# A change to a kernel

A Trainium2 kernel in raw Bass. Each change is traced through the code before it is run; then its result is given, and at the end why.

## The inputs

The reference program's inputs, by name, type and shape:

~~~text
x: float32 [32, 128, 256]
ctx_1024: float32 [32, 128, 256]
fside_1x16xSxS2_0: float32 [1, 16, 128, 128]
mask_BxS2_bk0: bool [32, 128]
g_xattn: float32 [1]
g_ffn: float32 [1]
L0_xattn_q_w: float32 [256, 256]
L0_xattn_q_b: float32 [256]
L0_xattn_k_w: float32 [256, 256]
L0_xattn_k_b: float32 [256]
L0_xattn_v_w: float32 [256, 256]
L0_xattn_v_b: float32 [256]
L0_xattn_o_w: float32 [256, 256]
L0_xattn_o_b: float32 [256]
L0_ffn_router_w: float32 [8, 256]
L0_ffn_expert_bias: float32 [8]
L0_ffn_w1: float32 [8, 512, 256]
L0_ffn_w3: float32 [8, 512, 256]
L0_ffn_w2: float32 [8, 256, 512]
L0_ffn_sw1: float32 [2, 512, 256]
L0_ffn_sw3: float32 [2, 512, 256]
L0_ffn_sw2: float32 [2, 256, 512]
~~~

## The kernel

This version passes the check below. Parts that the changes do not touch are left out, as marked.

~~~python
from contextlib import ExitStack
import concourse.bass as bass
from concourse import mybir
import numpy as np
ALU = mybir.AluOpType
ACT = mybir.ActivationFunctionType
AX = mybir.AxisListType
F32 = mybir.dt.float32
F16 = mybir.dt.float16
BF16 = mybir.dt.bfloat16
I32 = mybir.dt.int32
U8 = mybir.dt.uint8
P = 128
B, S, D = 32, 128, 256
NH, HD = 16, 16
E, NSH, HID = 8, 2, 512
C = D // P
KC = HID // P
# ... lines 19 to 34 stand in the diff
MASK_Q, MASK_K = 60000.0, -60000.0
MAX_CLAMP = 60000.0
ROW_MASK, ROW_MAX = 64, 96
MASK_Q_TWICE = float(np.array([MASK_Q, MASK_Q], np.float16).view(np.float32)[0])
def build(nc, x, ctxT, bias_q, bias_t, mask, g_att, g_ffn, attw, qkb, vb, ob,
          rw, eb, wall, out):
    es = ExitStack()
    with es:
        def sb(name, shape, dt):
            return es.enter_context(nc.sbuf_tensor(name, shape, dt))
        def sem(name):
            return es.enter_context(nc.semaphore(name))
        xs = sb("xs", [P, B, D], F32)
        stage = sb("stage", [P, 2, CHUNK], F32)
        ident = sb("ident", [P, P], F32)
# ... lines 50 to 52 left out
        zeros = sb("zeros", [P, D], F32)
        mean = sb("mean", [P, B], F32)
        rstd = sb("rstd", [P, B], F32)
        var_eps = sb("var_eps", [P, B], F32)
        std = sb("std", [P, B], F32)
        nmr = sb("nmr", [P, B], F32)
        gates = sb("gates", [P, 2], F32)
        graw = sb("graw", [P, 2], F32)
        rw_f = sb("rw_f", [P, C, E], F32)
        rwh = sb("rwh", [P, C, E], F16)
        rwl = sb("rwl", [P, C, E], F16)
        ebr = sb("ebr", [P, E], F32)
        WBYTES = NCHUNK * CHUNK * 4
# ... lines 66 to 69 left out
        def carve(shape, dt, size):
            n = size
            for k in shape:
                n *= k
            a = arena[:, cursor[0] // 2:(cursor[0] + n) // 2]
            cursor[0] += -(-n // 32) * 32
            assert cursor[0] <= ARENA, cursor[0]
            if dt != F16:
                a = a.bitcast(dt)
            if len(shape) > 1:
                names = "abcd"[:len(shape)]
                a = a.rearrange(f"p ({' '.join(names)}) -> p {' '.join(names)}",
                                **{m: k for m, k in zip(names, shape)})
            return a
        wparts = arena[:, 0:WBYTES // 2]
# ... lines 85 to 88 left out
        QS = [carve([NH, 2 * S], F16, 2) for _ in range(2)]
        KS = [carve([NH, 2 * S], F16, 2) for _ in range(2)]
# ... lines 91 to 114 left out
        awh = carve([4, C, D], F16, 2)
        awl = carve([4, C, D], F16, 2)
        qkbias = carve([4], F32, 4)
        vbr = carve([D], F32, 4)
        obr = carve([D], F32, 4)
# ... lines 120 to 135 stand in the diff
        iota_e = carve([E], F32, 4)
        iota_t = carve([SLOT_TILES], F32, 4)
        sm = carve([12, B], F32, 4)
# ... lines 139 to 145 stand in the diff
        pb = [es.enter_context(nc.psum_tensor(f"bank{i}", [P, 512], F32)) for i in range(8)]
        psT, psQ, psK, psC = pb[0], pb[1], pb[2], pb[3]
        psR = pb[6]
# ... lines 149 to 157 stand in the diff
        idents = sem("idents")
        stage_in = [sem("stage_in0"), sem("stage_in1")]
# ... lines 160 to 164 left out
        zero_out = sem("zero_out")
# ... lines 166 to 212 left out
        def words_high(a):
            return a.bitcast(BF16).rearrange("p (n two) -> p n two", two=2)[:, :, 1]
        def flat(a):
            return a.rearrange("p a b -> p (a b)")
# ... lines 217 to 225 left out
        def weight_parts(w):
            return (wparts[:, bass.ds(w * (2 * CHUNK), CHUNK)],
                    wparts[:, bass.ds(w * (2 * CHUNK) + CHUNK, CHUNK)])
        def lows(n):
            return (n if n <= 2 else 2 if n <= 4 else n - 2) if isinstance(n, int) else n - 2
        def act_high(act, k, slot, dst):
            act.wait_ge(stage_in[slot], k)
            nc.scalar.activation(dst, stage[:, slot, :], ACT.Copy).then_inc(stage_hi, 1)
        def pool_low(pool, n, slot, hi, lo):
            pool.wait_ge(stage_hi, n)
            nc.gpsimd.tensor_tensor(lo, stage[:, slot, :], hi, ALU.subtract).then_inc(stage_lo, 1)
        def pair_loop(eng, body):
# ... lines 238 to 242 left out
            body(NPAIR - 2, 0, NPAIR // 2 - 1)
            body(NPAIR - 1, 1, NPAIR // 2 - 1)
        def known(i):
            return isinstance(i, int)
        def before(i, n):
# ... lines 248 to 257 stand in the diff
        tr_mm = sem("tr_mm")
        th_ready = sem("th_ready")
        tl_ready = sem("tl_ready")
        router_mm = sem("router_mm")
        logit_ready = sem("logit_ready")
# ... lines 263 to 266 left out
        dve_passed = sem("dve_passed")
        pool_passed = sem("pool_passed")
# ... lines 269 to 275 stand in the diff
        hid_ready = sem("hid_ready")
        hlo_ready = sem("hlo_ready")
        y_mm = sem("y_mm")
        y_added = sem("y_added")
        y_copied = sem("y_copied")
        y_out = [sem("y_out0"), sem("y_out1")]
# ... lines 282 to 285 left out
        router_rows = sem("router_rows")
        LN_GROUPS = ((0, 8), (8, B - 8))
        def section(r):
# ... lines 289 to 300 stand in the diff
                n = (b - a) // 2
                body(a, 0, sect, prev, sect, 0)
                body(a + 1, 1, sect, sect, sect, 0)
                with eng.Fori(1, n - 1) as k:
# ... lines 305 to 309 left out
        def _(sp):
            def wait_stage_slot(n):
                sp.wait_ge(stage_hi, n - 1)
                sp.sem_inc(sp_passed, 1)
                sp.wait_ge(stage_lo, lows(n - 1))
            def load_stage(slot, src):
                sp.dma_start(stage[:, slot, :], src).then_inc(stage_in[slot], 16)
            xv = x.rearrange("b s d -> s b d")
            def load_x(q):
                sp.dma_start(xs[:, 8 * q:8 * q + 8, :], xv[:, 8 * q:8 * q + 8, :]).then_inc(x_in[q], 16)
            cv = ctxT.rearrange("(c p) t -> p c t", p=P)
            def load_ctx(i, p):
                sp.dma_start(cf[p].rearrange("p c b t -> p c (b t)"),
                             cv[:, :, bass.ds(i * (2 * S), 2 * S)]).then_inc(ctx_in[p], 16)
# ... lines 324 to 338 left out
            def stack(i, p):
# ... lines 340 to 347 left out
                row = m_scr[bass.ds(2 * i, 2), :].rearrange("b t -> (b t)").partition_broadcast(NH)
                sp.dma_start(KS[p][ROW_MASK:ROW_MASK + 1], row.unsqueeze(0)).then_inc(ks_in[p], 16)
            def max_row(i, p, b):
                sp.wait_ge(mrow_ready, 2 * i + b + 1)
                sp.dma_start(QS[p][ROW_MAX:ROW_MAX + 1, :, b * S:b * S + S], mrow[0:NH, b, :]).then_inc(m_in[b], 16)
# ... lines 353 to 359 left out
            sp.wait_ge(zeroed, 5)
            sp.wait_ge(const_rows, 2)
            sp.wait_ge(mask_out, 16)
# ... lines 363 to 367 left out
            def body(i, p, k):
                if upto(i, NPAIR - 3):
                    sp.wait_ge(ch_ready, i + 1)
                    sp.wait_ge(cl_ready, i + 1)
# ... lines 372 to 376 left out
                wait_stage_slot(FRONT + i)
                load_stage(p, wall[bass.ds(i, 1)].rearrange("a p n -> (a p) n"))
                if upto(i, NPAIR - 2):
                    max_row(i + 1, 1 - p, 0)
            pair_loop(sp, body)
# ... lines 382 to 393 stand in the diff
            def store_out(n, j):
# ... lines 395 to 403 stand in the diff
        def _(pool):
            nc.gpsimd.memset(ident[:, :], 0.0).then_inc(idents, 1)
            nc.gpsimd.memset(ident16[:, :], 0.0).then_inc(idents, 1)
            pool.wait_ge(idents, 2)
            nc.gpsimd.affine_select(out=ident[:, :], in_=ident[:, :], compare_op=ALU.not_equal, fill=1.0,
                                    base=0, pattern=[[-1, P]], channel_multiplier=1).then_inc(idents, 1)
            nc.gpsimd.affine_select(out=ident16[:, :], in_=ident16[:, :], compare_op=ALU.not_equal, fill=1.0,
                                    base=0, pattern=[[-1, P]], channel_multiplier=1).then_inc(idents, 1)
            for t in KS:
                nc.gpsimd.memset(flat(t), 1.0).then_inc(const_rows, 1)
# ... lines 414 to 416 left out
            def context_low(i, p):
# ... lines 418 to 420 left out
                nc.gpsimd.tensor_tensor(cl.rearrange("p c b t -> p (c b t)"), cf[p].rearrange("p c b t -> p (c b t)"),
                                        ch.rearrange("p c b t -> p (c b t)"), ALU.subtract).then_inc(cl_ready, 1)
            for k in range(FRONT + PRE_CHUNKS):
                hi, lo = front_parts(k) if k < FRONT else weight_parts(k - FRONT)
# ... lines 425 to 430 left out
            def add_output_bias(i):
                pool.wait_ge(xn_ready, 2 * i + 2)
                for b in range(2):
                    xb = xs[:, bass.ds(2 * i + b, 1), :].rearrange("p a d -> p (a d)")
                    nc.gpsimd.tensor_tensor(xb, xb, obr, ALU.add).then_inc(xb_ready, 1)
# ... lines 436 to 444 stand in the diff
                                        ALU.subtract).then_inc(prob_lo_pool, 1)
            add_output_bias(0)
            def body(i, p, k):
                if upto(i, NPAIR - 2):
# ... lines 449 to 451 left out
                if upto(i, NPAIR - 3):
                    context_low(i + 2, p)
                prob_low(i, 5)
# ... lines 455 to 465 stand in the diff
            nc.gpsimd.memset(ones, 1.0).then_inc(route_const, 1)
            nc.gpsimd.iota(iota_e, [[1, E]], base=0, channel_multiplier=0,
                           allow_small_or_imprecise_dtypes=True).then_inc(route_const, 1)
            nc.gpsimd.iota(iota_t, [[1, SLOT_TILES]], base=0, channel_multiplier=0,
                           allow_small_or_imprecise_dtypes=True).then_inc(route_const, 1)
            pool.wait_ge(route_const, 4)
# ... lines 472 to 478 stand in the diff
                nc.gpsimd.tensor_copy(slot_idx[p], slots[:, :, bass.ds(j, 1)].rearrange("p s a -> p (s a)"))\
                    .then_inc(idx_ready, 1)
                pool.wait_ge(idx_ready, n + 1)
                pool.sem_inc(pool_passed, 1)
            def scatter(j, p, used):
                pool.wait_ge(srow_made, j + 1)
                indices(j, j, p, scattered, used)
                for s in range(2):
                    nc.gpsimd.indirect_dma_start(
                        xslots, bass.IndirectOffsetOnAxis(ap=slot_idx[p][:, s:s + 1], axis=0),
                        srow[p], None).then_inc(scattered[p], 16)
# ... lines 490 to 515 stand in the diff
                for s in range(2):
                    nc.gpsimd.indirect_dma_start(
                        yg[p][:, s, :], None, yslots,
# ... lines 519 to 529 stand in the diff
                             (mrow_raw[0:B, :], mask), (qkbias, qkb),
                             (vbr, vb.partition_broadcast(P)), (obr, ob.partition_broadcast(P)),
                             (rw_f[:, :, :], rw.rearrange("(c p) e -> p c e", p=P)), (ebr[:, :], eb.partition_broadcast(P))):
                act.dma_start(dst, src).then_inc(const_in, 16)
            act.wait_ge(const_in, 16 * CONSTS)
            nc.scalar.activation(gates[:, :], graw[:, :], ACT.Tanh).then_inc(setup_act, 1)
            nc.scalar.activation(rwh[:, :, :], rw_f[:, :, :], ACT.Copy).then_inc(setup_act, 1)
            def context_high(i, p, k):
# ... lines 538 to 540 left out
                nc.scalar.activation(ch.rearrange("p c b t -> p (c b t)"), cf[p].rearrange("p c b t -> p (c b t)"),
                                     ACT.Copy).then_inc(ch_ready, 1)
            def xn_high(i):
# ... lines 544 to 546 left out
                nc.scalar.activation(xnh, psT[:, :].rearrange("p (b c t) -> p c b t", b=2, c=C),
                                     ACT.Copy).then_inc(xh_ready, 1)
            def proj_high(i, ps, parts, col, mm, sent, ready):
                act.wait_ge(mm, i + 1)
                if before(i, 1):
                    act.wait_ge(sent, 16 * i)
                for m in range(C):
                    nc.scalar.activation(parts[:, 0, m, :], ps[:, bass.ts(m, 2 * S)], ACT.Identity,
                                         bias=qkbias[:, col + m:col + m + 1]).then_inc(ready, 1)
# ... lines 556 to 578 left out
            def normalise(i, group):
# ... lines 580 to 582 left out
                for b in range(2):
                    nc.scalar.activation(xn[:, b, :], xs[:, bass.ds(2 * i + b, 1), :].rearrange("p a d -> p (a d)"),
                                         ACT.Identity, bias=nmr[:, bass.ds(2 * i + b, 1)],
                                         scale=rstd[:, bass.ds(2 * i + b, 1)]).then_inc(xn_ready, 1)
            for k in range(FRONT + PRE_CHUNKS):
                hi, lo = front_parts(k) if k < FRONT else weight_parts(k - FRONT)
# ... lines 589 to 605 left out
            def body(i, p, k):
                def exponentials(ns):
                    for n in ns:
# ... lines 609 to 611 left out
                        nc.scalar.activation(flat(prob[n % 4]), pb[6 + n % 2][:, :], ACT.Exp).then_inc(prob_ready, 1)
# ... lines 613 to 636 left out
            def split_high(r, p, sect=None):
                act.wait_ge(tr_mm, r + 1)
                if not (known(r) and r < 2):
                    if (sect or section(r - 2)) == "R":
# ... lines 641 to 686 stand in the diff
        def _(pe):
            mm = nc.tensor.matmul
            def transpose_xn(i):
# ... lines 690 to 694 left out
                for b in range(2):
                    for c in range(C):
                        k = b * C + c
                        last = nc.tensor.transpose(psT[:, bass.ts(k, P)], xn[:, b, bass.ts(c, P)], ident[:, :])
                last.then_inc(xt_mm, 1)
            def project_qk(ps, j, act_h, act_l, done):
                for m in range(C):
                    for c in range(C):
                        for w, a in ((awh, act_h), (awh, act_l), (awl, act_h)):
                            last = mm(ps[:, bass.ts(m, 2 * S)], w[:, j, c, bass.ts(m, P)],
# ... lines 705 to 707 left out
                last.then_inc(done, 1)
# ... lines 709 to 718 left out
            def project_v(i):
                pe.wait_ge(ql_ready, 2 * i + 2)
                for b in range(2):
# ... lines 722 to 724 left out
                    for c in range(C):
                        for a, w in ((ch, awh), (cl, awh), (ch, awl)):
                            last = mm(o, a[:, c, b, :], w[:, 2, c, :], start=False, stop=(c == C - 1 and w is awl))
                last.then_inc(v_mm, 1)
            def scores(i, p, b, k, half):
# ... lines 730 to 736 left out
                mm(bank[:, :], ident16[:, :], bq_f[:, bass.ts(k, 512)], start=True, stop=False,
                   skip_group_check=True)
                for h in range(QUAD):
                    last = mm(bank[:, bass.ts(h, S)], QS[p][0:ROW_MAX, QUAD * k + h, bass.ts(b, S)],
# ... lines 741 to 869 left out
            transpose_out(NPAIR - 1)
            project_out(NPAIR - 1)
            pe.wait_ge(x1_ready, B)
            def transpose_rows(r, p, sect, half):
# ... lines 874 to 936 stand in the diff
                if sect == "R":
                    pe.wait_ge(route, RANK_STEP)
                elif sect == "E":
                    pe.wait_ge(y_copied, r - 1 - RE)
                else:
                    pe.wait_ge(y_added, r - 1 - R1 if sect == "1" else r - 1 - R2 + HALF)
# ... lines 943 to 947 left out
            shared2 = 3 * 2 * CHUNK
            at_of = {}
            def body(r, p, sect, prev, nxt, k):
                if sect == "E" and p == 0:
                    if known(k) and k < 1:
                        pe.wait_ge(route, ROUTE_STEPS)
                        pe.sem_inc(pe_passed, 1)
# ... lines 955 to 986 stand in the diff
            V.memset(zeros[:, :], 0.0).then_inc(zeroed, 1)
            def clear_stack(p):
                V.memset(flat(QS[p]).bitcast(F32), 0.0).then_inc(zeroed, 1)
                dve.wait_ge(zeroed, 2 * p + 2)
                V.memset(flat(QS[p])[ROW_MASK:ROW_MASK + 1, :].bitcast(F32), MASK_Q_TWICE).then_inc(zeroed, 1)
            clear_stack(0)
            dve.wait_ge(const_in, 16 * CONSTS)
            V.tensor_scalar(mrow16[0:B, :], mrow_raw[0:B, :], MASK_K, None, ALU.mult).then_inc(setup_dve, 1)
            dve.wait_ge(stage_in[0], 16)
            V.tensor_scalar(stage[:, 0, 0:C * D], stage[:, 0, 0:C * D], HD ** -0.5, None, ALU.mult).then_inc(setup_dve, 1)
            V.tensor_scalar(qkbias[:, 0:C], qkbias[:, 0:C], HD ** -0.5, None, ALU.mult).then_inc(setup_dve, 1)
# ... lines 998 to 1003 left out
            def ln_variances(at, count):
# ... lines 1005 to 1011 left out
                V.tensor_scalar(var_eps[:, a], m2, 1.0 / D, EPS, ALU.mult, ALU.add).then_inc(ln_var, 1)
# ... lines 1013 to 1151 left out
            def row(j):
                return xs[:, bass.ds(j, 1), :].rearrange("p a d -> p (a d)")
            def make_rows(dst, j, made):
                V.tensor_scalar(dst, row(j), mean[:, bass.ds(j, 1)], rstd[:, bass.ds(j, 1)],
# ... lines 1156 to 1180 stand in the diff
                step[0] += 1
                ins.then_inc(route, 1)
                dve.wait_ge(route, step[0])
                return step[0]
            ie = iota_e.unsqueeze(1).to_broadcast([P, B, E])
# ... lines 1186 to 1208 left out
            while sh < B:
                V.tensor_copy(bb[:, 0:sh, :], a[:, 0:sh, :]).then_inc(route, 1)
                step[0] += 1
# ... lines 1212 to 1221 stand in the diff
            ca = cnt[:, 3]
            sh = 1
            while sh < E:
                V.tensor_copy(cb[:, 0:sh], ca[:, 0:sh]).then_inc(route, 1)
                step[0] += 1
                link(V.tensor_tensor(cb[:, sh:], ca[:, sh:], ca[:, 0:E - sh], ALU.add))
# ... lines 1228 to 1234 stand in the diff
                link(V.tensor_tensor(rt[:, 8], rt[:, 2 + k], a, ALU.mult))
                link(V.tensor_reduce(sm[:, 6 + k], rt[:, 8], AX.X, ALU.add))
                link(V.tensor_copy(slots[:, k, :], sm[:, 6 + k]))
            link(V.tensor_tensor(te_f, iota_t.unsqueeze(2).to_broadcast([P, SLOT_TILES, E]),
# ... lines 1239 to 1241 left out
            link(V.tensor_scalar(te_s, te_s, float(3 * 2 * CHUNK), None, ALU.mult))
            assert link(V.tensor_copy(te, te_s)) == ROUTE_STEPS
            dve.wait_ge(exp_ready, 1)
            link(V.tensor_scalar(sm[:, 8], sm[:, 5], 1.0, None, ALU.add))
# ... lines 1246 to 1255 stand in the diff
                                       op0=ALU.mult, op1=ALU.add).then_inc(comb_a, 1)
# ... lines 1257 to 1304 stand in the diff
    a = {k: np.asarray(v) for k, v in inputs.items()}
    con = np.ascontiguousarray
# ... lines 1307 to 1341 left out
~~~

## The check

Each version is built for the chip and then run in the instruction-level simulator with its race detector on. The run must end, and the outputs must be finite and agree with the reference within bounds. A version can fail by a data race, a semaphore race, a deadlock, NaN or inf, wrong values, a read of memory that it has not written, or a refusal by the build. The simulator fills memory that was never written with NaN and refuses most reads of bytes that still belong to an earlier tile.

## Change 1, to the kernel above

~~~diff
--- before.py
+++ after.py
@@ -19,16 +19,16 @@
 NPAIR = B // 2
 QUAD = 4
 NQ = NH // QUAD
-SLOT_TILES = 72
-HALF = B // 2
+W = 2 * P
+SLOT_TILES = 40
+HALF = NPAIR // 2
 CHUNK = 1024
 NCHUNK = 3 * (NSH + E)
 PRE_CHUNKS = 0
 ATT_CHUNKS = NPAIR
 EPS = 1e-5
 FRONT = 6
-ZERO_DMAS = NPAIR - 4
-ZERO_ROWS = SLOT_TILES // ZERO_DMAS
+ZERO_ROWS = SLOT_TILES * W // (P * NPAIR)
 LATE_CHUNKS = NCHUNK - NPAIR
 CONSTS = 8
 PICK_STEP, EXP_STEP, RANK_STEP, ROUTE_STEPS = 14, 15, 43, 54
@@ -120,16 +120,17 @@
         mrow_raw = carve([S], U8, 1)
         mrow16 = carve([S], F16, 2)
         cursor[0] = WBYTES
-        rows = [carve([D], F32, 4) for _ in range(2)]
-        xh = [carve([C, P], F16, 2) for _ in range(2)]
-        xl = [carve([C, P], F16, 2) for _ in range(2)]
+        rows = [carve([2, D], F32, 4) for _ in range(2)]
+        xh = [carve([C, W], F16, 2) for _ in range(2)]
+        xl = [carve([C, W], F16, 2) for _ in range(2)]
         sil = [carve([HID], F32, 4) for _ in range(2)]
         hid = [carve([HID], F32, 4) for _ in range(2)]
         hlo = [carve([HID], F16, 2) for _ in range(2)]
-        ysb = [carve([D], F32, 4) for _ in range(2)]
-        srow = [carve([D], F32, 4) for _ in range(2)]
-        yg = [carve([2, D], F32, 4) for _ in range(2)]
-        rt = carve([12, B, E], F32, 4)
+        ysb = [carve([2, D], F32, 4) for _ in range(2)]
+        srow = [carve([D], F32, 4) for _ in range(4)]
+        rt = carve([9, B, E], F32, 4)
+        yg_all = rt[:, 0:8].rearrange("p a b e -> p (a b e)").rearrange("p (n s d) -> p n s d", n=4, s=2)
+        yg = [yg_all[:, 2], yg_all[:, 3]]
         pick = carve([B, E], F16, 2)
         tri = carve([P], F16, 2)
         ones = carve([P], F16, 2)
@@ -139,7 +140,7 @@
         cnt = carve([8, E], F32, 4)
         cnt_i = carve([E], I32, 4)
         slots = carve([2, B], I32, 4)
-        slot_idx = [carve([2], I32, 4) for _ in range(2)]
+        slot_idx = [carve([2], I32, 4) for _ in range(4)]
         te_f = carve([SLOT_TILES, E], F32, 4)
         te_s = carve([SLOT_TILES], F32, 4)
         te = carve([SLOT_TILES], I32, 4)
@@ -149,9 +150,9 @@
         q_scr = nc.dram_tensor("q_scr", (2, 2, D, 2 * S), F16).ap()
         k_scr = nc.dram_tensor("k_scr", (2, 2, D, 2 * S), F16).ap()
         m_scr = nc.dram_tensor("m_scr", (B, S), F16).ap()
-        xslots = nc.dram_tensor("xslots", (SLOT_TILES * P, D), F32).ap()
-        yslots = nc.dram_tensor("yslots", (SLOT_TILES * P, D), F32).ap()
-        ysv = yslots.rearrange("(t p) d -> t p d", p=P)
+        xslots = nc.dram_tensor("xslots", (SLOT_TILES * W, D), F32).ap()
+        yslots = nc.dram_tensor("yslots", (SLOT_TILES * W, D), F32).ap()
+        xsv, ysv = (a.rearrange("(t w p) d -> t p w d", w=2, p=P) for a in (xslots, yslots))
         x_in = [sem(f"x_in{q}") for q in range(4)]
         const_in = sem("const_in")
         const_rows = sem("const_rows")
@@ -248,10 +249,10 @@
             return i >= n if known(i) else True
         def upto(i, n):
             return i <= n if known(i) else True
-        R1, RE, R2 = B, B + HALF, B + HALF + SLOT_TILES
-        RTOT = R2 + (B - HALF)
-        U1, UE, U2 = 0, 2 * HALF, 2 * HALF + SLOT_TILES
-        UTOT = U2 + 2 * (B - HALF)
+        R1, RE, R2 = NPAIR, NPAIR + HALF, NPAIR + HALF + SLOT_TILES
+        RTOT = R2 + (NPAIR - HALF)
+        UE, U2 = 4 * HALF, 4 * HALF + 2 * SLOT_TILES
+        UTOT = U2 + 4 * (NPAIR - HALF)
         route_const = sem("route_const")
         rows_made = sem("rows_made")
         rows_in = [sem("rows_in0"), sem("rows_in1")]
@@ -269,7 +270,7 @@
         pe_passed = sem("pe_passed")
         sp_passed = sem("sp_passed")
         srow_made = sem("srow_made")
-        scattered = [sem("scattered0"), sem("scattered1")]
+        scattered = [sem(f"scattered{n}") for n in range(4)]
         h1_mm = sem("h1_mm")
         h3_mm = sem("h3_mm")
         sil_ready = sem("sil_ready")
@@ -289,12 +290,12 @@
             return "R" if r < R1 else "1" if r < RE else "E" if r < R2 else "2"
         def last_unit(r, sect=None):
             sect = sect or section(r)
-            return {"1": 2 * (r - R1) + 1, "E": r - RE + UE, "2": 2 * (r - R2) + 1 + U2}[sect]
+            return {"1": 4 * (r - R1) + 3, "E": 2 * (r - RE) + UE + 1, "2": 4 * (r - R2) + U2 + 3}[sect]
         def steps(r, sect):
             if sect == "E":
-                return [(r - RE + UE, 1, 1)]
-            u = 2 * (r - R1) if sect == "1" else 2 * (r - R2) + U2
-            return [(u, 1, 0), (u + 1, 0, 1)]
+                return [(2 * (r - RE) + UE + j, j, j == 1) for j in range(2)]
+            u = 4 * (r - R1) if sect == "1" else 4 * (r - R2) + U2
+            return [(u + j, j, j == 3) for j in range(4)]
         def moe_loop(eng, body):
             for a, b, sect, prev, nxt in ((R1, RE, "1", None, "E"), (RE, R2, "E", "1", "2"),
                                           (R2, RTOT, "2", "E", None)):
@@ -382,12 +383,11 @@
             for w in range(PRE_CHUNKS + ATT_CHUNKS, NCHUNK):
                 wait_stage_slot(FRONT + w)
                 load_stage(w % 2, wall[w])
-            for s in range(2):
-                sp.wait_ge(scattered[s], 16 * B)
-            xsv = xslots.rearrange("(t p) d -> t p d", p=P)
+            for s in range(4):
+                sp.wait_ge(scattered[s], 8 * B)
             def load_rows(t, p):
                 sp.wait_ge(tr_mm, t + RE - 1)
-                sp.dma_start(rows[p], xsv[bass.ds(t, 1)].rearrange("a p d -> (a p) d")).then_inc(rows_in[p], 16)
+                sp.dma_start(rows[p], xsv[bass.ds(t, 1)].rearrange("a p w d -> (a p) w d")).then_inc(rows_in[p], 16)
             with sp.Fori(0, SLOT_TILES // 2) as k:
                 load_rows(2 * k, 0)
                 load_rows(2 * k + 1, 1)
@@ -395,9 +395,11 @@
                 sp.wait_ge(comb_b, n + 1)
                 sp.dma_start(out[bass.ds(j, 1)].rearrange("a s d -> (a s) d"), xs[:, bass.ds(j, 1), :].rearrange("p a d -> p (a d)")).then_inc(res_out, 16)
             store_out(0, 0)
-            with sp.Fori(1, HALF) as k:
-                store_out(2 * k - 1, k)
-                store_out(2 * k, k + HALF - 1)
+            store_out(1, 1)
+            with sp.Fori(1, HALF) as m:
+                for n in range(4):
+                    store_out(4 * m - 2 + n, 2 * m + (n if n < 2 else n - 4 + B // 2))
+            store_out(B - 2, B - 2)
             store_out(B - 1, B - 1)
             sp.wait_ge(res_out, 16 * B)
         @block.gpsimd
@@ -436,9 +438,6 @@
             pool.wait_ge(setup_dve, 5)
             zv = xslots.rearrange("(n p r) d -> n p r d", p=P, r=ZERO_ROWS)
             pool.wait_ge(zeroed, 1)
-            def zero_slots(n):
-                pool.dma_start(zv[bass.ds(n, 1)].rearrange("n p r d -> (n p) r d"),
-                               zeros[:, :].unsqueeze(1).to_broadcast([P, ZERO_ROWS, D])).then_inc(zero_out, 16)
             def prob_low(i, n):
                 pool.wait_ge(prob_ready, 8 * i + n + 1)
                 nc.gpsimd.tensor_tensor(flat(prob_lo[n % 4]), flat(prob[n % 4]), words_high(flat(prob[n % 4])),
@@ -455,11 +454,8 @@
                 prob_low(i, 7)
                 hi, lo = weight_parts(i)
                 pool_low(pool, FRONT + i + 1, p, hi, lo)
-                if not known(i):
-                    if p == 0:
-                        zero_slots(2 * k - 2)
-                    else:
-                        zero_slots(2 * k - 1)
+                pool.dma_start(zv[bass.ds(i, 1)].rearrange("n p r d -> (n p) r d"),
+                               zeros[:, :].unsqueeze(1).to_broadcast([P, ZERO_ROWS, D])).then_inc(zero_out, 16)
             pair_loop(pool, body)
             pool.wait_ge(x1_ready, B)
             nc.gpsimd.memset(tri, 1.0).then_inc(route_const, 1)
@@ -472,7 +468,7 @@
             nc.gpsimd.affine_select(out=tri, in_=tri, compare_op=ALU.is_gt, fill=0.0, base=0,
                                     pattern=[[1, P]], channel_multiplier=-1).then_inc(route_const, 1)
             pool.wait_ge(route, ROUTE_STEPS)
-            pool.wait_ge(zero_out, 16 * ZERO_DMAS)
+            pool.wait_ge(zero_out, 16 * NPAIR)
             def indices(n, j, p, users, used):
                 if used is not None:
                     pool.wait_ge(users[p], used)
@@ -490,26 +486,21 @@
             def late_chunk(m, p):
                 hi, lo = weight_parts(m + ATT_CHUNKS)
                 pool_low(pool, m + (FRONT + ATT_CHUNKS + 1), p, hi, lo)
-            late_chunk(0, 0)
-            scatter(0, 0, None)
-            scatter(1, 1, None)
-            late_chunk(1, 1)
-            scatter(2, 0, 32)
-            scatter(3, 1, 32)
+            def turn(k, used, chunks=True):
+                for n in range(4):
+                    if n % 2 == 0 and chunks:
+                        late_chunk(2 * k + n // 2, n // 2)
+                    scatter(4 * k + n, n, used)
+            turn(0, None)
             with pool.Fori(1, LATE_CHUNKS // 2) as k:
-                late_chunk(2 * k, 0)
-                scatter(4 * k, 0, 64 * k)
-                scatter(4 * k + 1, 1, 64 * k)
-                late_chunk(2 * k + 1, 1)
-                scatter(4 * k + 2, 0, 64 * k + 32)
-                scatter(4 * k + 3, 1, 64 * k + 32)
-            for j in range(2 * LATE_CHUNKS, B):
-                scatter(j, j % 2, 32 * (j // 2))
+                turn(k, 32 * k)
+            for k in range(LATE_CHUNKS // 2, B // 4):
+                turn(k, 32 * k, False)
             for s in range(2):
                 pool.wait_ge(y_out[s], 16 * (SLOT_TILES // 2))
             def gather(n, j, p, half):
                 if known(half) and half < 1:
-                    indices(B + n, j, p, scattered, 16 * B)
+                    indices(B + n, j, p, scattered, 8 * B)
                 else:
                     pool.wait_ge(comb_b, n - 1)
                     indices(B + n, j, p, gathered, 32 * half)
@@ -519,11 +510,11 @@
                         bass.IndirectOffsetOnAxis(ap=slot_idx[p][:, s:s + 1], axis=0)).then_inc(gathered[p], 16)
             gather(0, 0, 0, 0)
             gather(1, 1, 1, 0)
-            gather(2, HALF, 0, 1)
-            with pool.Fori(2, HALF) as k:
-                gather(2 * k - 1, k, 1, k - 1)
-                gather(2 * k, k + HALF - 1, 0, k)
-            gather(B - 1, B - 1, 1, HALF - 1)
+            with pool.Fori(1, HALF) as m:
+                for n in range(4):
+                    gather(4 * m - 2 + n, 2 * m + (n if n < 2 else n - 4 + B // 2), n % 2, 2 * m - 1 + n // 2)
+            gather(B - 2, B - 2, 0, B // 2 - 1)
+            gather(B - 1, B - 1, 1, B // 2 - 1)
         @block.scalar
         def _(act):
             for dst, src in ((graw[:, 0:1], g_att.partition_broadcast(P)), (graw[:, 1:2], g_ffn.partition_broadcast(P)),
@@ -641,46 +632,47 @@
                         act.wait_ge(router_mm, r - 1)
                     else:
                         act.wait_ge(h3_mm, last_unit(r - 2, sect) + 1)
-                nc.scalar.activation(flat(xh[p]), pb[7 * p][:, 0:D], ACT.Copy).then_inc(th_ready, 1)
+                nc.scalar.activation(flat(xh[p]), pb[7 * p][:, :], ACT.Copy).then_inc(th_ready, 1)
             def write_rows(r, p):
                 if not (known(r) and r < 2):
                     act.wait_ge(tr_mm, r - 1)
-                nc.scalar.activation(rows[p], xs[:, bass.ds(r, 1), :].rearrange("p a d -> p (a d)"), ACT.Identity,
-                                     bias=nmr[:, bass.ds(r, 1)], scale=rstd[:, bass.ds(r, 1)]).then_inc(router_rows, 1)
+                for t in range(2):
+                    j = bass.ds(2 * r + t, 1)
+                    nc.scalar.activation(rows[p][:, t, :], xs[:, j, :].rearrange("p a d -> p (a d)"), ACT.Identity,
+                                         bias=nmr[:, j], scale=rstd[:, j]).then_inc(router_rows, 1)
             take_roots(3, 0, B)
             act.wait_ge(ln_ready, 3)
             write_rows(0, 0)
             write_rows(1, 1)
             split_high(0, 0)
-            with act.Fori(1, B // 2) as k:
+            with act.Fori(1, NPAIR // 2) as k:
                 write_rows(2 * k, 0)
                 split_high(2 * k - 1, 1, "R")
                 write_rows(2 * k + 1, 1)
                 split_high(2 * k, 0, "R")
-            split_high(B - 1, 1)
+            split_high(NPAIR - 1, 1)
             act.wait_ge(route, EXP_STEP)
             nc.scalar.activation(sm[:, 5, :], sm[:, 4, :], ACT.Exp).then_inc(exp_ready, 1)
             split_high(R1, 0)
             def copy_y(t, p, k):
-                act.wait_ge(y_mm, t + UE + 1)
+                act.wait_ge(y_mm, 2 * t + (UE + 2))
                 if not (known(k) and k < 1):
                     act.wait_ge(y_out[p], 16 * k)
-                nc.scalar.activation(ysb[p], pb[1 + 5 * p][:, 0:D], ACT.Copy).then_inc(y_copied, 1)
+                nc.scalar.activation(flat(ysb[p]), pb[1 + 5 * p][:, :], ACT.Copy).then_inc(y_copied, 1)
                 act.wait_ge(y_copied, t + 1)
-                act.dma_start(ysv[bass.ds(t, 1)].rearrange("a p d -> (a p) d"), ysb[p]).then_inc(y_out[p], 16)
+                act.dma_start(ysv[bass.ds(t, 1)].rearrange("a p w d -> (a p) w d"), ysb[p]).then_inc(y_out[p], 16)
             def body(r, p, sect, prev, nxt, k):
-                for u, first_unit, last in steps(r, sect):
-                    q = p if sect == "E" else 1 - first_unit
+                for u, j, last in steps(r, sect):
                     act.wait_ge(h1_mm, u + 1)
                     if not (known(u) and u < 2):
                         act.wait_ge(hid_ready, u - 1)
-                    nc.scalar.activation(sil[q], pb[2 + 2 * q][:, :], ACT.Silu).then_inc(sil_ready, 1)
+                    nc.scalar.activation(sil[j % 2], pb[2 + 2 * (j % 2)][:, :], ACT.Silu).then_inc(sil_ready, 1)
                     if last and nxt is not None:
                         split_high(r + 1, 1 - p, None if known(r) else sect)
-                    if sect == "1" and last and not (known(r) and r - R1 >= LATE_CHUNKS):
-                        act_high(act, 16 * ((FRONT + ATT_CHUNKS) // 2 + 1) + 16 * k, p,
-                                 weight_parts(r + (ATT_CHUNKS - R1))[0])
-                    if first_unit and prev == "E":
+                    if sect == "1" and j % 2 and not (known(r) and r - R1 >= LATE_CHUNKS // 2):
+                        act_high(act, 16 * ((FRONT + ATT_CHUNKS) // 2 + p + 1) + 32 * k, j // 2,
+                                 weight_parts(2 * r + (ATT_CHUNKS - 2 * R1 + j // 2))[0])
+                    if j == 0 and prev == "E":
                         copy_y(r - 1 - RE, 1 - p, (r - 1 - RE) // 2 if known(r) else k if p else k - 1)
             moe_loop(act, body)
         @block.tensor
@@ -874,63 +866,70 @@
                 if sect == "E":
                     pe.wait_ge(rows_in[p], 16 * (half + 1))
                 elif sect == "R":
-                    pe.wait_ge(router_rows, r + 1)
+                    pe.wait_ge(router_rows, 2 * r + 2)
                 else:
-                    pe.wait_ge(rows_made, r + 1 - R1 if sect == "1" else r + 1 - R2 + HALF)
+                    pe.wait_ge(rows_made, 2 * r + 2 * (1 - R1 if sect == "1" else 1 - R2 + HALF))
                 if not (known(r) and r < 2):
                     pe.wait_ge(tl_ready, r - 1)
                 for c in range(C):
-                    last = nc.tensor.transpose(pb[7 * p][:, bass.ts(c, P)], rows[p][:, bass.ts(c, P)], ident[:, :])
+                    for t in range(2):
+                        last = nc.tensor.transpose(pb[7 * p][:, bass.ts(2 * c + t, P)], rows[p][:, t, bass.ts(c, P)],
+                                                   ident[:, :])
                 last.then_inc(tr_mm, 1)
             def router(r, p):
                 pe.wait_ge(tl_ready, r + 1)
                 if not (known(r) and r < 2):
                     pe.wait_ge(logit_ready, r - 1)
-                for c in range(C):
-                    for a, w in ((xh[p], rwh), (xl[p], rwh), (xh[p], rwl)):
-                        last = mm(pb[2 + p][:, 0:E], a[:, c, :], w[:, c, :],
-                                  start=(c == 0 and a is xh[p] and w is rwh), stop=(c == C - 1 and w is rwl))
+                for t in range(2):
+                    for c in range(C):
+                        for a, w in ((xh[p], rwh), (xl[p], rwh), (xh[p], rwl)):
+                            last = mm(pb[2 + p][:, bass.ts(t, E)], a[:, c, bass.ts(t, P)], w[:, c, :],
+                                      start=(c == 0 and a is xh[p] and w is rwh), stop=(c == C - 1 and w is rwl))
                 last.then_inc(router_mm, 1)
             transpose_rows(0, 0, "R", 0)
             transpose_rows(1, 1, "R", 0)
             router(0, 0)
-            with pe.Fori(1, B // 2) as k:
+            with pe.Fori(1, NPAIR // 2) as k:
                 transpose_rows(2 * k, 0, "R", k)
                 router(2 * k - 1, 1)
                 transpose_rows(2 * k + 1, 1, "R", k)
                 router(2 * k, 0)
-            router(B - 1, 1)
+            router(NPAIR - 1, 1)
             pe.wait_ge(route, PICK_STEP)
             pe.wait_ge(route_const, 5)
-            pe.wait_ge(logit_ready, B)
+            pe.wait_ge(logit_ready, NPAIR)
             mm(psR[:, 0:B * E], tri, flat(pick), start=True, stop=True)
             mm(psR[:, B * E:], ones, flat(pick), start=True, stop=True).then_inc(rank_mm, 1)
             transpose_rows(R1, 0, "1", 0)
-            def up(u, q, p, at):
+            def up(u, q, p, at, g):
                 if not (known(u) and u < 2):
                     pe.wait_ge(hid_ready, u - 1)
                 for j, done in ((0, h1_mm), (1, h3_mm)):
-                    base = at + j * 2 * CHUNK
-                    for m in range(KC):
+                    for m in range(2):
                         for c in range(C):
-                            hi = wparts[:, bass.ds(base + c * HID + m * P, P)]
-                            lo = wparts[:, bass.ds(base + CHUNK + c * HID + m * P, P)]
-                            o = pb[2 + 2 * q + j][:, bass.ts(m, P)]
+                            col = j * 2 * CHUNK + c * HID + (2 * g + m) * P
+                            hi = wparts[:, bass.ds(at + col, P)]
+                            lo = wparts[:, bass.ds(at + (col + CHUNK), P)]
+                            o = pb[2 + 2 * q + j][:, bass.ts(m, W)]
                             mm(o, hi, xh[p][:, c, :], start=(c == 0), stop=False)
                             mm(o, hi, xl[p][:, c, :], start=False, stop=False)
                             last = mm(o, lo, xh[p][:, c, :], start=False, stop=(c == C - 1))
                     last.then_inc(done, 1)
-            def down(u, q, p, at, first, last_unit):
+            def down(u, q, p, at, g, first, last_unit):
                 pe.wait_ge(hlo_ready, u + 1)
-                o = pb[1 + 5 * p][:, 0:D]
                 hi = words_high(hid[q])
-                base = at + 2 * 2 * CHUNK
-                for k in range(KC):
-                    w_hi = wparts[:, bass.ds(base + k * D, D)]
-                    w_lo = wparts[:, bass.ds(base + CHUNK + k * D, D)]
-                    mm(o, hi[:, bass.ts(k, P)], w_hi, start=(first and k == 0), stop=False)
-                    mm(o, hi[:, bass.ts(k, P)], w_lo, start=False, stop=False)
-                    last = mm(o, hlo[q][:, bass.ts(k, P)], w_hi, start=False, stop=(last_unit and k == KC - 1))
+                for t in range(2):
+                    o = pb[1 + 5 * p][:, bass.ts(t, D)]
+                    for m in range(2):
+                        col = 2 * 2 * CHUNK + (2 * g + m) * D
+                        w_hi = wparts[:, bass.ds(at + col, D)]
+                        w_lo = wparts[:, bass.ds(at + (col + CHUNK), D)]
+                        rows_of = bass.ts(2 * m + t, P)
+                        mm(o, hi[:, rows_of], w_hi, start=(first and t == 0 and m == 0), stop=False,
+                           skip_group_check=True)
+                        mm(o, hi[:, rows_of], w_lo, start=False, stop=False, skip_group_check=True)
+                        last = mm(o, hlo[q][:, rows_of], w_hi, start=False, stop=(last_unit and m == 1),
+                                  skip_group_check=True)
                 last.then_inc(y_mm, 1)
             def wait_y_bank(r, sect=None):
                 sect = sect or section(r - 2)
@@ -955,32 +954,28 @@
                         at_of[0], at_of[1] = experts_at(0, 2)
                     else:
                         at_of[-1], at_of[0], at_of[1] = experts_at(2 * k - 1, 3)
-                for j, (u, first, last) in enumerate(steps(r, sect)):
-                    q = p if sect == "E" else j
-                    at = at_of[p] if sect == "E" else j * shared2
-                    if first:
+                for u, j, last in steps(r, sect):
+                    at = at_of[p] if sect == "E" else j // 2 * shared2
+                    if j == 0:
                         pe.wait_ge(tl_ready, r + 1)
-                    if sect == "E":
                         if known(r) and r == RE:
                             pe.wait_ge(stage_hi, FRONT + NCHUNK)
                             pe.wait_ge(stage_lo, lows(FRONT + NCHUNK))
-                            pe.wait_ge(y_added, HALF - 1)
-                        if known(r) and r == RE + 1:
-                            pe.wait_ge(y_added, HALF)
-                    up(u, q, p, at)
+                    up(u, j % 2, p, at, j % 2)
                     if last and nxt is not None:
                         transpose_rows(r + 1, 1 - p, nxt, 0 if nxt != sect else k + p)
                     if j == 1:
                         wait_y_bank(r, None if known(r) else sect)
-                        down(u - 1, 1 - q, p, 0, True, False)
+                    if j:
+                        down(u - 1, (j - 1) % 2, p, at_of[p] if sect == "E" else (j - 1) // 2 * shared2,
+                             (j - 1) % 2, j == 1, False)
                     elif prev == "E":
-                        wait_y_bank(r - 1, None if known(r) else sect)
-                        before_at = at_of[0] if p else at_of[-1] if sect == "E" else at_of[1]
-                        down(u - 1, 1 - q, 1 - p, before_at, True, True)
+                        at = at_of[0] if p else at_of[-1] if sect == "E" else at_of[1]
+                        down(u - 1, 1, 1 - p, at, 1, False, True)
                     elif prev is not None:
-                        down(u - 1, 1 - q, 1 - p, shared2, False, True)
+                        down(u - 1, 1, 1 - p, shared2, 1, False, True)
             moe_loop(pe, body)
-            down(UTOT - 1, 1, 1, shared2, False, True)
+            down(UTOT - 1, 1, 1, shared2, 1, False, True)
         @block.vector
         def _(dve):
             V = nc.vector
@@ -1156,25 +1151,26 @@
                                 ALU.subtract, ALU.mult).then_inc(made, 1)
             def split_low(r, p):
                 dve.wait_ge(th_ready, r + 1)
-                V.tensor_tensor(flat(xl[p]), pb[7 * p][:, 0:D], flat(xh[p]), ALU.subtract).then_inc(tl_ready, 1)
+                V.tensor_tensor(flat(xl[p]), pb[7 * p][:, :], flat(xh[p]), ALU.subtract).then_inc(tl_ready, 1)
             lg = rt[:, 0]
             def logits(r, p):
                 dve.wait_ge(router_mm, r + 1)
-                V.tensor_tensor(lg[:, bass.ds(r, 1), :].rearrange("p a e -> p (a e)"), pb[2 + p][:, 0:E], ebr[:, :],
-                                ALU.add).then_inc(logit_ready, 1)
-            def shared_rows(r, p, j):
+                V.tensor_tensor(lg[:, bass.ds(2 * r, 2), :], pb[2 + p][:, 0:2 * E].rearrange("p (t e) -> p t e", t=2),
+                                ebr[:, :].unsqueeze(1).to_broadcast([P, 2, E]), ALU.add).then_inc(logit_ready, 1)
+            def shared_rows(r, p, n):
                 dve.wait_ge(tr_mm, r - 1)
-                make_rows(rows[p], j, rows_made)
+                for t in range(2):
+                    make_rows(rows[p][:, t, :], 2 * n + t, rows_made)
             dve.wait_ge(stats_done, 2 * B)
             ln_variances(0, B)
             ln_scales(3, 0, B)
-            with dve.Fori(0, B // 2) as k:
+            with dve.Fori(0, NPAIR // 2) as k:
                 for p in range(2):
                     split_low(2 * k + p, p)
                     logits(2 * k + p, p)
             dve.wait_ge(ln_ready, 3)
             shared_rows(R1, 0, 0)
-            dve.wait_ge(logit_ready, B)
+            dve.wait_ge(logit_ready, NPAIR)
             dve.wait_ge(route_const, 5)
             step = [0]
             def link(ins):
@@ -1212,10 +1208,10 @@
                 link(V.tensor_tensor(bb[:, sh:, :], a[:, sh:, :], a[:, 0:B - sh, :], ALU.add))
                 a, bb = bb, a
                 sh *= 2
-            link(V.tensor_scalar(cnt[:, 0], a[:, B - 1, :], float(P - 1), None, ALU.add))
+            link(V.tensor_scalar(cnt[:, 0], a[:, B - 1, :], float(W - 1), None, ALU.add))
             link(V.tensor_tensor(a, a, tot, ALU.subtract))
             link(V.tensor_copy(cnt_i, cnt[:, 0]))
-            link(V.tensor_scalar(cnt_i, cnt_i, 7, None, ALU.logical_shift_right))
+            link(V.tensor_scalar(cnt_i, cnt_i, W.bit_length() - 1, None, ALU.logical_shift_right))
             link(V.tensor_copy(cnt[:, 1], cnt_i))
             ca, cb = cnt[:, 1], cnt[:, 2]
             link(V.tensor_copy(cnt[:, 3], cnt[:, 1]))
@@ -1228,7 +1224,7 @@
                 ca, cb = cb, ca
                 sh *= 2
             link(V.tensor_tensor(cnt[:, 4], ca, cnt[:, 1], ALU.subtract))
-            link(V.tensor_scalar(cnt[:, 5], cnt[:, 4], float(P), None, ALU.mult))
+            link(V.tensor_scalar(cnt[:, 5], cnt[:, 4], float(W), None, ALU.mult))
             link(V.tensor_tensor(a, a, cnt[:, 5].unsqueeze(1).to_broadcast([P, B, E]), ALU.add))
             link(V.tensor_tensor(flat(a), flat(a), psR[:, 0:B * E], ALU.add))
             for k in range(2):
@@ -1246,10 +1242,10 @@
             link(V.reciprocal(sm[:, 9], sm[:, 8]))
             link(V.tensor_scalar(sm[:, 10], sm[:, 9], gates[:, 1:2], None, ALU.mult))
             link(V.tensor_tensor(sm[:, 11], sm[:, 10], sm[:, 5], ALU.mult))
-            def scatter_rows(j, p, half):
-                if not (known(half) and half < 1):
-                    dve.wait_ge(scattered[p], 32 * half)
-                make_rows(srow[p], j, srow_made)
+            def scatter_rows(j, n, used):
+                if used is not None:
+                    dve.wait_ge(scattered[n], used)
+                make_rows(srow[n], j, srow_made)
             def combine(n, j, p, half):
                 dve.wait_ge(gathered[p], 32 * (half + 1))
                 V.scalar_tensor_tensor(out=row(j), in0=yg[p][:, 0, :], scalar=sm[:, 10, bass.ds(j, 1)], in1=row(j),
@@ -1257,48 +1253,51 @@
                 dve.wait_ge(comb_a, n + 1)
                 V.scalar_tensor_tensor(out=row(j), in0=yg[p][:, 1, :], scalar=sm[:, 11, bass.ds(j, 1)], in1=row(j),
                                        op0=ALU.mult, op1=ALU.add).then_inc(comb_b, 1)
-            def add_shared(j, p):
-                V.scalar_tensor_tensor(out=row(j), in0=pb[1 + 5 * p][:, 0:D], scalar=gates[:, 1:2], in1=row(j),
-                                       op0=ALU.mult, op1=ALU.add).then_inc(y_added, 1)
+            def add_shared(n, p):
+                both = xs[:, bass.ds(2 * n, 2), :]
+                V.scalar_tensor_tensor(out=both, in0=pb[1 + 5 * p][:, :].rearrange("p (t d) -> p t d", t=2),
+                                       scalar=gates[:, 1:2], in1=both, op0=ALU.mult, op1=ALU.add).then_inc(y_added, 1)
             shared_rows(R1 + 1, 1, 1)
             split_low(R1, 0)
             def body(r, p, sect, prev, nxt, k):
-                for j, (u, first, last) in enumerate(steps(r, sect)):
-                    q = p if sect == "E" else j
+                for u, j, last in steps(r, sect):
+                    q = j % 2
                     dve.wait_ge(h3_mm, u + 1)
                     dve.wait_ge(sil_ready, u + 1)
                     if not (known(u) and u < 2):
                         dve.wait_ge(y_mm, u - 1)
                     V.tensor_tensor(hid[q], sil[q], pb[3 + 2 * q][:, :], ALU.mult).then_inc(hid_ready, 1)
+                    dve.wait_ge(hid_ready, u + 1)
+                    V.tensor_tensor(hlo[q], hid[q], words_high(hid[q]), ALU.subtract).then_inc(hlo_ready, 1)
                     if last and nxt is not None:
                         split_low(r + 1, 1 - p)
-                    dve.wait_ge(hid_ready, u + 1)
-                    V.tensor_tensor(hlo[q], hid[q], words_high(hid[q]), ALU.subtract).then_inc(hlo_ready, 1)
-                    if first and prev in ("1", "2"):
+                    if j == 0 and prev in ("1", "2"):
                         dve.wait_ge(y_mm, u)
                         add_shared(r - 1 - R1 if prev == "1" else r - 1 - R2 + HALF, 1 - p)
-                    if sect == "1" and j == 0:
-                        scatter_rows(2 * r - 2 * R1, 0, r - R1)
-                        scatter_rows(2 * r - (2 * R1 - 1), 1, r - R1)
+                    if sect == "1":
+                        scatter_rows(4 * r - (4 * R1 - j), j, None if known(k) and 2 * k + p < 1 else 64 * k + 32 * p)
                     if last and sect == "1" and not (known(r) and r + 2 >= RE):
                         shared_rows(r + 2, p, r + 2 - R1)
-                    if sect == "E" and known(r) and r + 2 >= R2:
+                    if last and sect == "E" and known(r) and r + 2 >= R2:
                         shared_rows(r + 2, p, r + 2 - R2 + HALF)
                     if last and sect == "2" and not (known(r) and r + 2 >= RTOT):
                         shared_rows(r + 2, p, r + 2 - R2 + HALF)
                 if sect == "2":
-                    m = r - R2
                     if known(r) and r == R2:
                         combine(0, 0, 0, 0)
+                        combine(1, 1, 1, 0)
                     else:
-                        combine(2 * m - 1, m, 1, m - 1)
-                        dve.wait_ge(y_added, m + HALF)
-                        combine(2 * m, m + HALF - 1, 0, m)
+                        for n in range(4):
+                            if n == 2:
+                                dve.wait_ge(y_added, 2 * k + (p + HALF))
+                            combine(8 * k + (4 * p - 2 + n), 4 * k + (2 * p + (n if n < 2 else n - 4 + B // 2)), n % 2,
+                                    4 * k + (2 * p - 1 + n // 2))
             moe_loop(dve, body)
             dve.wait_ge(y_mm, UTOT)
-            add_shared(B - 1, 1)
-            dve.wait_ge(y_added, B)
-            combine(B - 1, B - 1, 1, HALF - 1)
+            add_shared(NPAIR - 1, 1)
+            dve.wait_ge(y_added, NPAIR)
+            combine(B - 2, B - 2, 0, B // 2 - 1)
+            combine(B - 1, B - 1, 1, B // 2 - 1)
 def kernel(**inputs):
     import concourse.bacc as bacc
     from concourse.bass_utils import run_bass_kernel_spmd
~~~

### Trace

1. Hunks in order.
 - Constants: W=256, SLOT_TILES 72→40, HALF 16→8, ZERO_ROWS becomes 5.
 - Arena: `rows`, `xh`, `xl`, `ysb` double; `srow` and `slot_idx` get four slots; `rt` goes 12→9; `yg` aliases `rt`.
 - DRAM views `xsv`, `ysv`; section bounds R1, RE, R2, UE, U2; four `scattered` semaphores; `steps`, `last_unit`.
 - SP: scattered waits, row loads, output order.
 - Pool: zero DMAs in all pairs, `turn`, gathers.
 - ACT: 512-wide `split_high`, `write_rows`, `copy_y`, late `act_high`.
 - PE: transposes, router, `up`, `down` with halves sharing banks 1 and 6, removed `y_added` waits.
 - DVE: `logits`, `shared_rows`, shift by 8, `scatter_rows`, `add_shared`, `combine`.

2. Do the slots suffice? Assignments are 32·128·2 = 8192, or 32 tiles of 256. Rounding over 8 experts gives at most 39 whole tiles, so 40 holds them. `W.bit_length() - 1` is 8, matching `W - 1` and `float(W)`. Zeroing covers 16·128·5 = 10240 rows = 40·256, and `zero_out` reaches 16·16, the awaited value. The scatter stays in bounds over zeroed rows.

3. Space: rows +2048, xh and xl +2048, ysb +2048, srow +2048, slot_idx +64. Against that yg −4096, rt −3072, te_f −1024, and te_s, te, iota_t −384. The sum is −320 bytes. `yg_all` needs 4·2·256 = 2048 floats and rt[:, 0:8] has 8·32·8 = 2048. yg sits in rt rows 4 to 7. Printed rt uses end in the routing links; Pool waits `route, ROUTE_STEPS` long before any gather. Whether unprinted lines use rt[:, 9] or above is not shown.

4. Sections: R1=16, RE=24, R2=64, RTOT=72; UE=32, U2=112, UTOT=144. Section 1 has four units per r, E two, section 2 four. `last_unit(16)`=3, `last_unit(24)`=33, `last_unit(71)`=143. `split_high(r+1)` in a Fori has r ≥ a+2, so r−1 lies in the same section and `sect` is right.

5. Router: each `write_rows` adds 2, and PE waits `2*r+2`. Transposes place block 2c+t, equal to xh's [C, W] layout. Bank 2+p holds two E-wide groups one after the other; the second start clears bits, not finished data, as the Trainium skill says in PSUM — Partial Sum Buffer. Logits then read 2E columns after `router_mm`.

6. `up`: each unit fills [2, 256] columns of its bank; the m=0 group is complete before the m=1 start. `hid_ready, u-1` covers the reuse of banks 2 to 5. Hidden block order is (m, t), and `down` reads `bass.ts(2*m+t, P)`. Weight row 2g+m agrees with `up`.

7. Does `down` lose half t=1, which has no start? Only `first and t == 0 and m == 0` starts. That clears the whole bank's bits over all four quadrants, so the first t=1 matmul overwrites and later ones add. No other start enters banks 1 or 6 before the row's last unit: section 1 does units 0,1,2 at j=1,2,3 and unit 3 at the next j=0. E weights are right too: at r=25 the closing call uses at_of[0], at r=26 at_of[-1], at r=64 at_of[1].

8. Do the removed `y_added` waits expose banks 1 and 6? At r=24, j=1, `wait_y_bank` sees section(22)="1" and waits y_added ≥ 7, so add_shared(6) has freed bank 1. At r=25 it waits 8. At r=26 it waits y_copied ≥ 1, at r=64 y_copied ≥ 39, at r=66 y_added ≥ 9. At r=16 and 17 it waits RANK_STEP, past the bank-6 reads. Apart from r=16, whose bank 1 was attention's `psQ`, each is the exact earlier owner.

9. `copy_y(0)` waits y_mm ≥ 34: units 0..33 include both of tile 0. For tile 39 the value is 112, issued by PE at r=64, j=0. y_out has 20 DMAs per slot. The view (t w p) puts w in `rows[p][:, w, :]` and `ysb` alike. Is "(a p)" mergeable though strides do not nest? a has size 1, and the passing `slots[...]` rearrange merges a size-1 dim across a stride of B; that is weaker evidence, since there the size-1 dim is inner.

10. Rows: transpose_rows(16) waits rows_made 2; at r=64 it waits 2·(1+8)=18, with 16 made before and shared_rows(64) at r=62 adding 2. SP's load t=0 waits tr_mm ≥ 23, so transpose 22 has left rows[0]. Load and transpose halves are 0,0,1,1, matching `k + p`.

11. Scatter: at r−R1 = 2k+p, slot j has been used that many times, 32 counts each: `64*k + 32*p`. The first trip passes None; the last, r=23, waits 224. Total is 256 = 8·B, as SP and the first gathers wait. Only one pair of DMAs per semaphore is in flight, so no count is met early. Pool's turn k waits 32k, with k=7 unrolled without chunks.

12. Late chunks: m = 2(r−16)+j//2; stage_in needs 16·(11+1+(2k+p)), equal to the printed expression. r ≤ 22 gives 14 chunks, and turns 0..6 consume 14. Can the ring deadlock? DVE at r, j=0 waits for scatter 4(r−17), behind late_chunk(2(r−17)), whose high half ACT writes at r−1, j=1. That needs stage loading behind the low half two chunks earlier, from the turn before. DVE has already served every unit of r−1, so the chain goes backward. At j=3 it needs ACT's r−1, j=3, whose split_high needs rows made at r−2. No cycle.

13. Are rows changed before their readers? add_shared(n) at r=17+n touches 2n, 2n+1; scatter rows up to 4n+3 are already made. In section 2 at m, combines take rows 2m, 2m+1, then 2m+14, 2m+15 after y_added ≥ m+8. Numbers are 4m−2+n; for m=7 they are 26..29 on rows 14,15,28,29, then 30 and 31. Gather and store use the same formulas, with half 2m−1+n//2. `comb_b, n-1` frees yg[n%2]. Shared rows 16+ are made two rows ahead, before any combine of them.

14. Does the first combine block? At r=64 DVE has done all units and shared_rows(66) before combine(0). Gathers need copy_y(39), which ACT reaches at j=0. It proceeds.

15. DVE now computes hlo before split_low. PE needs tl_ready only at the next j=0 and for transpose r+2, so the swap delays but orders nothing wrongly. hid and hlo rewrites wait y_mm ≥ u−1, so down of u−2 is done.

16. No printed line yields a fault. The riskiest access is the second half of the shared y bank written without a start; `start=(first and t == 0 and m == 0)` closes it together with `wait_y_bank`. Residual doubt rests on unprinted rt indices and the "(a p) w d" merge at build. The forecast is a pass.

Verdict before the run: it passes the check (chance of passing: 79 in 100).

### Result

The version deadlocked.

~~~text
DeadlockException: Deadlock detected!
simulate(): machine quiescent with 7 timeline(s) still parked — deadlock:
  Core 0: PL waits for DVE, DVE waits for ACT, ACT waits for PE, PE waits for SP, SP waits for PL.
  The program has branches, so an instruction said to be still to come may never run.
  Core 0: PL is stuck at I-917 (EventSemaphore, just before kernel.py:475): srow_made (Sem182) is 31 and must be >= 32. DVE I-9453 (TensorScalarPtr, kernel.py:1150) would add 1, but comes 1 instruction after I-9451, where DVE is stuck.
  Core 0: DVE is stuck at I-9451 (TensorTensor, kernel.py:1154): th_ready (Sem170) is 24 and must be >= 25. ACT I-1894 (Activation, kernel.py:635) would add 1, but comes 1 instruction after I-1893, where ACT is stuck; 11 more instructions would add to it.
  Core 0: ACT is stuck at I-1893 (EventSemaphore, just before kernel.py:635): tr_mm (Sem169) is 24 and must be >= 25. PE I-5168 (Matmult, kernel.py:876) would add 1, but comes 4 instructions after I-5164, where PE is stuck; 11 more instructions would add to it.
  Core 0: PE is stuck at I-5164 (EventSemaphore, just before kernel.py:876): rows_in0 (Sem167) is 0 and must be >= 16. SP I-374 (DMACopy, kernel.py:390) would add 16, but comes 4 instructions after I-361, where SP is stuck.
  Core 0: SP is stuck at I-361 (RegisterMove, just after kernel.py:317): scattered3 (Sem186) is 224 and must be >= 256. PL I-923 (DMACopy, kernel.py:483) would add 16, but comes 4 instructions after I-917, where PL is stuck; 1 more instruction would add to it.
~~~

## Trying a fix

Pool has `srow_made` 31 and needs 32, the row that DVE makes for j = 3 of r = 23. In `body` DVE calls `split_low(r + 1, 1 - p)` before `scatter_rows`, so it waits for `th_ready` 25. ACT needs `tr_mm` 25 for that, and PE's transpose for r = 24 needs `rows_in0` 16. SP loads those rows only after `scattered3` reaches 256; it is 224, and the missing 32 come from scatter 31, where Pool waits. The old code made scatter rows at j = 0; the change's `if sect == "1":` with one row per unit puts the last one behind `split_low`. A repair has to issue that row before the wait on section E's rows. Moving `split_low` below `scatter_rows` does so and keeps the four slots, their counts and the other units' order.

~~~diff
--- before.py
+++ after.py
@@ -1270,6 +1270,4 @@
                     dve.wait_ge(hid_ready, u + 1)
                     V.tensor_tensor(hlo[q], hid[q], words_high(hid[q]), ALU.subtract).then_inc(hlo_ready, 1)
-                    if last and nxt is not None:
-                        split_low(r + 1, 1 - p)
                     if j == 0 and prev in ("1", "2"):
                         dve.wait_ge(y_mm, u)
@@ -1277,4 +1275,6 @@
                     if sect == "1":
                         scatter_rows(4 * r - (4 * R1 - j), j, None if known(k) and 2 * k + p < 1 else 64 * k + 32 * p)
+                    if last and nxt is not None:
+                        split_low(r + 1, 1 - p)
                     if last and sect == "1" and not (known(r) and r + 2 >= RE):
                         shared_rows(r + 2, p, r + 2 - R1)
~~~

At r = 23 DVE needs only `scattered3` 224, already reached, and then makes row 31. Pool can bring the count to 256, SP loads tile 0, and PE, ACT and `split_low(24)` follow. For earlier r the scatter wait leans on Pool's previous turn, whose late chunks ACT splits during r - 1, so no new ring appears. No count or space changes. The remaining risk is a fault in section E or 2 that the deadlock hid. Chance of passing: 86 in 100.

The patched version passed the check.

The run confirms that the cycle is gone and that nothing hidden behind it fails the check; the patched version was not run on a chip. The patch cures the fault by reordering two calls, with the four slots and all counts kept. It gives up an overlap: at j=3 of r=17 to 22, `split_low` now also stands behind the wait for a free `srow` slot, though its section 1 row needs no scatter. By the same chain of waits, placing it later only at r=23 would be enough; that version was not run.

## Why change 1 failed

An engine's stream is in order, so an item must not stand behind a wait that is met only after that item. The rule comes from the code, where every link is such a stream or a semaphore wait. In the passing kernel both rows of an r were made at `sect == "1" and j == 0`, ahead of the last unit's `split_low`. A chip would hang too; the Trainium skill's Debugging Trainium Hangs names unsatisfiable waits as a cause.

The trace in hindsight. Step 12 went wrong. It took up the j=3 case and closed it with "it needs ACT's r−1, j=3, whose split_high needs rows made at r−2. No cycle." The sentence about `split_high` is true: ACT at r−1, j=3 splits row r, which is always a section 1 row. "No cycle" does not follow, because DVE's own `split_low(r + 1, 1 - p)` at j=3, which ran before the scatter row, was not followed. At the boundary r=23 `nxt` is "E", so `split_low(24)` rests on `rows_in`, not on `rows_made`.

Step 10 gave SP's first load only the wait "tr_mm ≥ 23" and left out the `scattered` waits printed just above it. Step 11 found the total of 256 equal to what SP awaits, but did not ask whether DVE can issue row 31 before it needs SP.

Step 15 looked at `split_low` only for its lateness, not for what waits behind it. Step 16's pass falls with these. The arena sum of −320 bytes, the section bounds and the `y_added` values recount correctly, and the patched version passed with all of them unchanged.

To carry over. When a change moves a producer from a section's early unit to its last one, run the section's final trip by hand: list every wait that precedes the last item on that engine, and follow each through the next section's loads to see whether it needs the full count.
